# A change to a kernel

A Trainium2 kernel in raw Bass. Each change is traced through the code before it is run; then its result is given, and at the end why.

## The inputs

From the reference program:

~~~python
kernel_name = 'mk_decoder_postln_d2_seqx_r4_166b43'
~~~

The reference program's inputs, by name, type and shape:

~~~text
x: float32 [4, 512, 256]
ctx_768: float32 [4, 1024, 192]
L0_attn_w_attn: float32 [768, 256]
L0_attn_b_attn: float32 [768]
L0_attn_w_proj: float32 [256, 256]
L0_attn_b_proj: float32 [256]
L0_xattn_Wq: float32 [256, 256]
L0_xattn_bq: float32 [256]
L0_xattn_Wk: float32 [256, 192]
L0_xattn_bk: float32 [256]
L0_xattn_Wv: float32 [256, 192]
L0_xattn_bv: float32 [256]
L0_xattn_Wo: float32 [256, 256]
L0_xattn_bo: float32 [256]
L0_ffn_norm_gamma: float32 [256]
L0_ffn_slot_norm_gamma: float32 [256]
L0_ffn_slot_embeds: float32 [8, 128, 256]
L0_ffn_w1: float32 [8, 256, 1024]
L0_ffn_b1: float32 [8, 1024]
L0_ffn_w2: float32 [8, 1024, 256]
L0_ffn_b2: float32 [8, 256]
L1_attn_w_qkv: float32 [256, 768]
L1_attn_w_o: float32 [256, 256]
L1_xattn_wq: float32 [256, 256]
L1_xattn_bq: float32 [256]
L1_xattn_wk: float32 [192, 256]
L1_xattn_bk: float32 [256]
L1_xattn_wv: float32 [192, 256]
L1_xattn_bv: float32 [256]
L1_xattn_wo: float32 [256, 256]
L1_xattn_bo: float32 [256]
L1_ffn_ln1_g: float32 [256]
L1_ffn_ln1_b: float32 [256]
L1_ffn_ln2_g: float32 [256]
L1_ffn_ln2_b: float32 [256]
L1_ffn_Wq: float32 [256, 256]
L1_ffn_bq: float32 [256]
L1_ffn_Wk: float32 [256, 256]
L1_ffn_bk: float32 [256]
L1_ffn_Wv: float32 [256, 256]
L1_ffn_bv: float32 [256]
L1_ffn_Wp: float32 [256, 256]
L1_ffn_bp: float32 [256]
L1_ffn_gate_W: float32 [256, 8]
L1_ffn_gate_b: float32 [8]
L1_ffn_exp_W1: float32 [8, 256, 1024]
L1_ffn_exp_b1: float32 [8, 1024]
L1_ffn_exp_W2: float32 [8, 1024, 256]
L1_ffn_exp_b2: float32 [8, 256]
~~~

## The kernel

This version passes the check below. Parts that the changes do not touch are left out, as marked.

~~~python
import itertools
import math
from contextlib import ExitStack, contextmanager
from dataclasses import dataclass
import concourse.bass as bass
from concourse import mybir
import numpy as np
F32 = mybir.dt.float32
F32R = mybir.dt.float32r
BF16 = mybir.dt.bfloat16
U32 = mybir.dt.uint32
ALU = mybir.AluOpType
ACT = mybir.ActivationFunctionType
AX_X = mybir.AxisListType.X
P = 128
BATCH, SEQ, D = 4, 512, 256
T = BATCH * SEQ
NT = T // P
QT = SEQ // P
DK = D // P
CTX_SEQ, CTX_D = 1024, 192
CT = BATCH * CTX_SEQ
HEADS, HD = 16, 16
GH = 4
GROUPS = HEADS // GH
GD = GH * HD
NG = BATCH * GROUPS
EXPERTS, SLOTS, HID = 8, 128, 1024
HM = HID // P
TILES = 2 * T // P + EXPERTS - 1
# ... lines 31 to 33 left out
def wait_for(eng, sem, count):
    if isinstance(count, int) and count <= 0:
        return
    eng.wait_ge(sem, count)
class Core:
    def __init__(self, nc, ctx, args, out):
        self.nc, self.ctx, self.args, self.out = nc, ctx, args, out
        self.slot_stored = [ctx.enter_context(nc.semaphore(f"slot_stored{i}")) for i in range(8)]
        self.slot_count = [0] * 8
        self.psum = ctx.enter_context(nc.psum_tensor("psum", [P, 8, BANK], F32))
    def sem(self, name):
        sem = self.stage_ctx.enter_context(self.nc.semaphore(name))
        self.stage_sems.append(sem)
        return sem
# ... lines 48 to 59 left out
    def keep(self, name, shape, dt=F32):
        return self.ctx.enter_context(self.nc.sbuf_tensor(name, shape, dt))
    def dram(self, name, shape, dt=F32):
        return self.nc.dram_tensor(name, shape, dt, kind="Internal").ap()
# ... lines 64 to 69 left out
def stage_constants(c):
    nc = c.nc
    c.x_tok = c.keep("x_tok", [P, NT, D])
    c.ident = c.keep("ident", [P, P])
    c.ident_bf = c.keep("ident_bf", [P, P], BF16)
    c.pick = c.keep("pick", [P, 2, P], F32R)
# ... lines 76 to 80 left out
    c.made = c.ctx.enter_context(nc.semaphore("const_made"))
    filled = c.sem("const_filled")
    with (nc.sbuf_tensor("tri_kq", [P, P], BF16) as tri_kq,
          nc.sbuf_tensor("chosen", [P, 2, P], BF16) as chosen, nc.Block() as block):
# ... lines 85 to 134 left out
        def sb(n, shape, dt=F32):
            return ctx.enter_context(nc.sbuf_tensor(f"{name}_{n}", shape, dt))
# ... lines 137 to 144 left out
            keep_tok = sb("rows", [P, tiles, D])
        coef_in, dve, rooted = c.sem(f"{name}_coef_in"), c.sem(f"{name}_dve"), c.sem(f"{name}_rooted")
        rows_ready, turned, evacuated = c.sem(f"{name}_rows_ready"), c.sem(f"{name}_turned"), c.sem(f"{name}_evacuated")
        stored = c.sem(f"{name}_stored")
        passes = int(layernorm) + int(affine is not None)
        rows = keep_tok if (affine or rms) else src
# ... lines 151 to 253 left out
def stage_between(c, name, front=None, layernorm=False, affine=None, rms=None, rows_to=None,
                  project=None, out=None, prefetch=()):
    nc, a = c.nc, c.args
    with ExitStack() as ctx:
        def sb(n, shape, dt=F32):
            return ctx.enter_context(nc.sbuf_tensor(f"{name}_{n}", shape, dt))
        def sem(n):
            return c.sem(f"{name}_{n}")
        CHUNKS = NT // QT
        rows = rows_to if (affine or rms) else c.x_tok
        passes = (["plain"] if layernorm else []) + (["affine"] if affine else [])
# ... lines 265 to 274 stand in the diff
        coefs = list(affine or ()) + ([rms] if rms else [])
        coef = [sb(f"coef{i}", [P, D]) for i in range(len(coefs))]
        squares = sb("squares", [P, 2, D]) if rms else None
        jobs, w_loads, no_bias = [], [], []
        jobs_before = [0] * (CHUNKS + 1)
        def add_jobs(n, what, src, rows_of, tiles, chunk, per):
# ... lines 281 to 315 left out
        stored, base = c.slot_stored, list(c.slot_count)
        halves, out_stored = sem("halves"), sem("out_stored")
        with nc.Block() as block:
            @block.sync
            def _(sp):
                for tile, ap in zip(coef, coefs):
                    sp.dma_start(tile[:, :], ap.partition_broadcast(P)).then_inc(coef_in, 16)
                for dst, src, columns in w_loads:
                    sp.dma_start(dst, src, allow_slow_non_contiguous=columns).then_inc(w_in, 16)
                for dst, src, sem_of in prefetch:
                    sp.dma_start(dst, src).then_inc(sem_of, 16)
                for u, (kind, _, _, _, _, dst, part, first, per) in enumerate(jobs):
                    sp.wait_ge(bank_read, u + 1)
                    b, at = first // per, first % per
                    if kind == "split":
                        row = b * D + part * P
                        sp.dma_start(dst[:, row:row + P, at:at + BANK].rearrange("a p t -> p a t"),
                                     held[:, u % HELD, :, :]).then_inc(stored[u % HELD], 16)
                    else:
                        kt = at // P + 2 * part
# ... lines 336 to 341 stand in the diff
                        sp.dma_start(out[n].rearrange("(q p) d -> p q d", p=P),
                                     rows[:, n * QT:(n + 1) * QT, :]).then_inc(out_stored, 16)
                    sp.wait_ge(out_stored, 16 * CHUNKS)
                for s in range(HELD):
                    c.slot_count[s] += 16 * len(range(s, len(jobs), HELD))
                    wait_for(sp, stored[s], c.slot_count[s])
            @block.gpsimd
# ... lines 349 to 360 stand in the diff
                    for t in range(n * QT, n * QT + QT):
                        wait_for(pe, added, t - 1)
                        for e in range(EXPERTS):
                            ins = pe.matmul(c.psum[:, FRONT_BANK + t % 2, 0:D], front[1][:, e, t, :],
                                            front[2][:, e, t // QT, :], start=e == 0, stop=e == EXPERTS - 1)
# ... lines 366 to 375 left out
                def products(first, end):
                    for u in range(first, end):
# ... lines 378 to 380 left out
                        for half in range(1 if kind == "split" else 2):
                            for k in range(2):
# ... lines 383 to 385 left out
                                else:
                                    t = token + (2 * part + half) * P
                                    ins = pe.matmul(c.psum[:, bank, half * D:(half + 1) * D], src[:, k, t:t + P],
# ... lines 389 to 395 stand in the diff
                        if project:
                            if n == 1:
# ... lines 398 to 401 left out
            def _(act):
                def heads(first, end):
                    for u in range(first, end):
                        kind, _, _, _, b, _, part, _, _ = jobs[u]
                        if kind == "split":
                            act.wait_ge(bank_full, u + 1)
                            if u >= HELD:
                                act.wait_ge(stored[u % HELD], base[u % HELD] + 16 * (u // HELD))
# ... lines 410 to 443 left out
            def _(v):
# ... lines 445 to 493 left out
                def tails(first, end):
                    nonlocal heads
                    for u in range(first, end):
                        kind, _, _, _, b, _, part, _, _ = jobs[u]
                        bank = c.psum[:, JOB_BANK + u % JOB_BANKS, :]
                        if kind == "split":
                            heads += 1
                            v.wait_ge(head_done, heads)
                            v.scalar_tensor_tensor(held[:, u % HELD, 1, :].bitcast(F32R), bank, b[:, part:part + 1],
                                                   held[:, u % HELD, 0, :], ALU.add, ALU.subtract).then_inc(bank_read, 1)
                        else:
                            v.wait_ge(bank_full, u + 1)
                            if u >= HELD:
                                v.wait_ge(stored[u % HELD], base[u % HELD] + 16 * (u // HELD))
                            v.tensor_copy(held[:, u % HELD, 0, :].rearrange("p (g t d) -> p t g d", g=GROUPS, t=2),
# ... lines 509 to 519 stand in the diff
                                                       c.x_tok[:, t, :], ALU.mult, ALU.add
                                                       ).then_inc(added if x else halves, 1)
                        return
                    for t in tiles:
                        v.wait_ge(projected, t + 1)
                        v.tensor_tensor(c.x_tok[:, t, :], c.psum[:, FRONT_BANK + t % 2, 0:D], c.x_tok[:, t, :],
# ... lines 526 to 538 left out
NB = 4
HELD = 4
# ... lines 541 to 579 left out
        pieces = [("xturn", slot, k) for k in range(DK)] + [("bias", slot, 0)]
# ... lines 581 to 596 left out
    pieces = [("oturn", slot, 0), ("oproj", slot, 0), ("oturn", slot, 1), ("stats", slot, 0), ("oproj", slot, 1)]
# ... lines 598 to 600 left out
        pieces = [x for x in pieces if x[0] != "stats"]
# ... lines 602 to 608 left out
    add = [("gate_add", slot, t) for t in range(QT)]
    turn = [("gate_turn", slot, k) for k in range(DK)]
    top = [("gate_top", slot, part) for part in range(4)]
    place = [("gate_place", slot, part) for part in range(3)] + [("gate_send", slot, 0)]
# ... lines 613 to 615 left out
def attention_plan(layers, pieces, contexts):
# ... lines 617 to 627 left out
        whole, at, out = sum(cost for _, cost in events) or 1, 0, []
# ... lines 629 to 632 left out
    def body(n):
# ... lines 634 to 653 left out
        for t in range(steps):
# ... lines 655 to 680 left out
            share(own, t + 1, steps)
        assert not units and not own
    for n in range(-3, groups + 1):
        for event in contexts.get(n, ()):
            plan.append(event)
# ... lines 686 to 692 stand in the diff
    scale = 1.0 / float(HD) ** 0.5
    def layer_of(n):
# ... lines 695 to 721 left out
        for ring, kinds in (("S", S_KINDS), ("U", U_KINDS)):
# ... lines 723 to 727 left out
    with ExitStack() as ctx:
        def sb(n, shape, dt=F32):
            return ctx.enter_context(nc.sbuf_tensor(f"{name}_{n}", shape, dt))
        def sem(n):
            return c.sem(f"{name}_{n}")
# ... lines 733 to 736 left out
        def part_of(whole, at, *shape):
            flat = whole[:, at:at + shape[0] * math.prod(shape[1:])]
            axes = "abc"[:len(shape)]
            return flat.rearrange(f"p ({' '.join(axes)}) -> p {' '.join(axes)}", **dict(zip(axes, shape)))
# ... lines 741 to 756 left out
        oT, xT = sb("oT", [P, 2, DK, P]), sb("xT", [P, DK, SEQ])
        CTX_WORDS, HELD_WORDS = 2 * 2 * CTX_SEQ, HELD * 2 * BANK
        held = part_of(up_flat, CTX_WORDS, HELD, 2, BANK) if gate else sb("held", [P, HELD, 2, BANK])
        masked = sb("masked", [P, 2, SEQ])
        whole = [sb(f"whole{i}", [P, BANK]) for i in range(2)]
# ... lines 762 to 773 left out
            rows = sb("rows", [P, QT, D])
# ... lines 775 to 789 left out
        for i, layer in enumerate(layers):
# ... lines 791 to 821 left out
            if layer.affine:
                for j, key in enumerate(("gain", "add")):
# ... lines 824 to 830 stand in the diff
                          (gate_b[:, :], a["L1_ffn_gate_b"].partition_broadcast(P), False),
                          (gate_gain[:, :], a["L1_ffn_ln2_g"].partition_broadcast(P), False),
# ... lines 833 to 835 left out
            logits, top = sb("logits", [P, QT, E]), sb("top", [P, QT, 8])
            top_at, top_f = sb("top_at", [P, QT, 8], U32), sb("top_f", [P, QT, 8])
            number, less, region = sb("number", [P, TILES]), sb("less", [P, E, E]), sb("region", [P, E])
            tri, ones = sb("tri", [P, P], BF16), sb("ones", [P, P], BF16)
            lead, ratio, total = sb("lead", [P, NT]), sb("ratio", [P, NT]), sb("total", [P, NT])
            pick, both = [sb(f"pick{x}", [P, NT, E]) for x in range(2)], sb("both", [P, NT, E], BF16)
            earlier = sb("earlier", [P, NT + 1, E], BF16)
            rank_at, picked, place_f = sb("rank_at", [P, QT, E]), sb("picked", [P, QT, E]), sb("place_f", [P, 2, NT])
# ... lines 844 to 857 stand in the diff
        v_in = [sem(f"v_in{i}") for i in range(2)]
        stored = [sem(f"stored{i}") for i in range(HELD)]
# ... lines 860 to 862 left out
        ring_full = {"S": sem("score_ring_full"), "U": sem("unit_ring_full")}
        ring_read = {"S": sem("score_ring_read"), "U": sem("unit_ring_read")}
# ... lines 865 to 909 left out
        with nc.Block() as block:
            @block.sync
            def _(sp):
# ... lines 913 to 943 left out
                        sp.wait_ge(ring_full["S"], ring_at["S"][("scores", n - NB, (layer_of(n - NB).key_tiles - 1, 1)), 1] + 1)
# ... lines 945 to 992 left out
                def load_down():
                    last = layer_of(NGT - 1).key_tiles - 1
                    for n, freed in ((NGT - 4, (0,)), (NGT - 3, (1, 4)), (NGT - 2, (2,)), (NGT - 1, (3, 5)), (None, (6, 7))):
# ... lines 996 to 999 left out
                        for e in freed:
                            sp.dma_start(gate["down"][:, e, :, :], a["L1_ffn_exp_W2"][e].rearrange("(m p) n -> p m n", p=P)
                                         ).then_inc(gate["down_in"], 16)
# ... lines 1003 to 1021 left out
                    elif event in held_at:
                        store(event)
                for i in range(HELD):
# ... lines 1025 to 1030 stand in the diff
                for tile in no_bias + [shift[:, :, :]]:
                    pool.memset(tile, 0.0).then_inc(cleared, 1)
                for tile in v_aug:
                    pool.memset(tile[:, :, :, :], 1.0).then_inc(cleared, 1)
                pool.wait_ge(cleared, len(no_bias) + 3)
# ... lines 1036 to 1041 stand in the diff
                    pool.iota(less[:, :, :], [[1, E], [-1, E]], base=0, channel_multiplier=0,
# ... lines 1043 to 1048 stand in the diff
                    pool.affine_select(out=tri[:, :], in_=ones[:, :], compare_op=ALU.is_gt, fill=0.0, base=0,
                                       pattern=[[1, P]], channel_multiplier=-1).then_inc(gate_numbers, 1)
                def augment(n):
# ... lines 1052 to 1058 left out
                    pool.tensor_tensor(v_aug[n % 2][:, 0:kt, :, 0:HD],
                                       v_raw[n % 2][:, 0:kt, :].rearrange("p t (j d) -> p t j d", d=HD),
                                       own.to_broadcast([P, kt, GH, HD]), ALU.add).then_inc(augmented, 1)
# ... lines 1062 to 1111 left out
                def apply(slot):
                    done = norm_at[slot]
                    if slot == applied_late:
                        return
                    pool.wait_ge(aggregated, QT * (done + 1))
# ... lines 1117 to 1120 left out
                    for t in range(QT):
                        pool.tensor_scalar(x_of(slot)[:, t, :], x_of(slot)[:, t, :], mean_var[:, t, 0:1], rstd[:, t:t + 1],
                                           ALU.subtract, ALU.mult).then_inc(applied, 1)
# ... lines 1124 to 1130 left out
                def gate_send(slot):
                    b = slot % BATCH
                    pool.wait_ge(gate_placed, b + 1)
# ... lines 1134 to 1139 stand in the diff
                            pool.indirect_dma_start(gate["rows_dram"][:, :], bass.IndirectOffsetOnAxis(ap=at, axis=0),
# ... lines 1141 to 1146 stand in the diff
                    newton(slot_root[:, :], EXPERTS, slot_inverted)
                def tail(event):
# ... lines 1149 to 1151 left out
                    pool.tensor_tensor(held[:, at % HELD, 1, :], whole[split_at[event] % 2][:, :], held[:, at % HELD, 0, :],
                                       ALU.subtract).then_inc(tail_done, 1)
# ... lines 1154 to 1458 left out
            def _(v):
# ... lines 1460 to 1556 left out
                        v.scalar_tensor_tensor(soft["rows"][:, e, :], soft["rows"][:, e, :], slot_root[:, e:e + 1], slot_gain[:, :],
                                               ALU.mult, ALU.mult).then_inc(slot_ready, 1)
                def rms_row(slot, t, scale):
                    v.scalar_tensor_tensor(soft["rows"][:, slot % BATCH * QT + t, :], x_of(slot)[:, t, :], scale[:, t:t + 1],
                                           rms_gain[:, :], ALU.mult, ALU.mult).then_inc(spread, 1)
# ... lines 1562 to 1585 left out
                def gate_do(ins, wait=True):
                    nonlocal gate_steps
                    ins.then_inc(gate_step, 1)
                    gate_steps += 1
                    if wait:
                        v.wait_ge(gate_step, gate_steps)
# ... lines 1592 to 1659 left out
                def gate_place(event):
# ... lines 1661 to 1668 left out
                    v.tensor_copy(place[:, :, tiles], place_f[:, :, tiles]).then_inc(gate_placed, 1)
                    if b == BATCH - 1:
                        gate_tiles()
                def gate_tiles():
# ... lines 1673 to 1678 left out
                    last = last_tile[:, :].unsqueeze(1).to_broadcast([P, TILES, E])
                    gate_do(v.tensor_tensor(past[:, :, :], last, number[:, :].unsqueeze(2).to_broadcast([P, TILES, E]), ALU.is_le))
                    gate_do(v.tensor_reduce(owner[:, :], past[:, :, :], axis=AX_X, op=ALU.add))
                    gate_do(v.tensor_scalar(owner[:, :], owner[:, :], float(E - 1), None, ALU.min))
                    gate_do(v.tensor_copy(expert_of[:, :], owner[:, :]), wait=False)
                    gate_do(v.tensor_tensor(past[:, :, :], past[:, :, :], last, ALU.mult))
                    gate_do(v.tensor_reduce(begun[:, :], past[:, :, 0:E - 1], axis=AX_X, op=ALU.max))
# ... lines 1686 to 1697 stand in the diff
                    v.tensor_tensor(share[:, :, 1], ratio[:, :], share[:, :, 0], ALU.mult).then_inc(gate_done, 1)
                    v.wait_ge(gate_done, 1)
                def pre_step(event):
                    kind, slot, _ = event
                    done = pre_at[slot]
                    gain, add = weights[slots[slot].name, "gain"], weights[slots[slot].name, "add"]
                    if kind == "pre_scale":
                        wait_weights(v, slot)
                        v.wait_ge(pre_inverted, done + 1)
# ... lines 1707 to 1713 left out
                    else:
                        v.wait_ge(pre_done, QT * (done + 1))
                        for t in range(QT):
                            v.tensor_tensor(rows[:, t, :], rows[:, t, :], add[:, :], ALU.add).then_inc(rows_ready, 1)
# ... lines 1718 to 1764 left out
        def sb(n, shape, dt=F32):
            return ctx.enter_context(nc.sbuf_tensor(f"{name}_{n}", shape, dt))
        up = [sb(f"up{i}", [P, DK, HID]) for i in range(2)]
# ... lines 1768 to 1786 left out
                def body(e, pair, r):
                    wait_for(sp, s_down, tiles * (e - 1))
                    one = bass.ds(e, 1)
                    sp.dma_start(up[r][:, :, :], w1[one, :, :].rearrange("o (k p) n -> p (o k) n", p=P)).then_inc(up_in[r], 16)
                    sp.dma_start(up_bias[r][:, :], b1[one, :, :].rearrange("o p m -> p (o m)")).then_inc(up_in[r], 16)
                    sp.dma_start(down[r][:, :, :], w2[one, :, :].rearrange("o (m p) n -> p (o m) n", p=P)).then_inc(down_in[r], 16)
                    wait_for(sp, s_read, tiles * (e - 1))
                    sp.dma_start(down_bias[r][:, :], b2[one, :].rearrange("o n -> (o n)").partition_broadcast(P)
                                 ).then_inc(down_in[r], 16)
# ... lines 1796 to 1798 left out
                def body(e, pair, r):
                    pe.wait_ge(up_in[r], (pair + 1) * per_load)
                    for m in range(HM):
                        wait_for(pe, s_gelu, e * HM + m - UP_BANKS + 1)
                        for k in range(DK):
                            ins = pe.matmul(c.psum[:, m % UP_BANKS, :], up[r][:, k, m * P:(m + 1) * P],
                                            tokens_of(e, k), start=k == 0, stop=k == DK - 1)
                        ins.then_inc(s_up, 1)
                    pe.wait_ge(down_in[r], (pair + 1) * per_load)
                    for t in range(tiles):
                        wait_for(pe, s_read, (e - 1) * tiles + t + 1)
                        for m in range(HM):
                            if t == 0:
                                pe.wait_ge(s_gelu, e * HM + m + 1)
                            ins = pe.matmul(c.psum[:, 4 + t, 0:D], hidden[:, m, t * P:(t + 1) * P],
                                            down[r][:, m, :], start=m == 0, stop=m == HM - 1)
                        ins.then_inc(s_down, 1)
# ... lines 1816 to 1818 left out
                def body(e, pair, r):
                    act.wait_ge(up_in[r], (pair + 1) * per_load)
                    wait_for(act, s_down, e * tiles)
                    for m in range(HM):
                        act.wait_ge(s_up, e * HM + m + 1)
                        act.activation(hidden[:, m, :], c.psum[:, m % UP_BANKS, :], ACT.Gelu,
                                       bias=up_bias[r][:, m:m + 1]).then_inc(s_gelu, 1)
# ... lines 1826 to 1828 left out
                def body(e, pair, r):
                    v.wait_ge(down_in[r], (pair + 1) * per_load)
                    for t in range(tiles):
                        v.wait_ge(s_down, e * tiles + t + 1)
                        v.tensor_tensor(eo[:, bass.ds(e, 1), t, :], c.psum[:, 4 + t, 0:D].unsqueeze(1),
                                        down_bias[r][:, :].unsqueeze(1), ALU.add).then_inc(s_read, 1)
# ... lines 1835 to 1838 left out
        def keep(n, shape):
            return ctx.enter_context(nc.sbuf_tensor(f"soft_{n}", shape, F32))
# ... lines 1841 to 1848 left out
def stage_soft_routes(c, h_tok, slot_T, slots_T, combine):
    nc = c.nc
    with ExitStack() as ctx:
        def sb(n, shape, dt=F32):
            return ctx.enter_context(nc.sbuf_tensor(f"route_{n}", shape, dt))
        def sem(n):
            return c.sem(f"route_{n}")
# ... lines 1856 to 1859 left out
        soft = [i for i, job in enumerate(jobs) if job[0] != "slots"]
        place = {i: n for n, i in enumerate(soft)}
        DEEP, TURN_BANK = 3, 6
# ... lines 1863 to 1878 left out
        with nc.Block() as block:
# ... lines 1880 to 1951 left out
            def _(act):
# ... lines 1953 to 1969 left out
                def slots(i):
                    _, b, k = jobs[i]
                    act.wait_ge(s_full, i + 1)
                    pair = 2 * (i % DEEP)
# ... lines 1974 to 1976 left out
                for i in range(len(jobs) + 2):
                    if i in place:
                        exps(i)
                    if i - 2 in place:
                        evacuate(i - 2)
# ... lines 1982 to 1996 stand in the diff
    with ExitStack() as ctx:
        def sb(n, shape, dt=F32):
            return ctx.enter_context(nc.sbuf_tensor(f"routed_{n}", shape, dt))
        def sem(n):
            return c.sem(f"routed_{n}")
        bias = sb("bias", [P, EXPERTS * HM])
        rows = [sb(f"rows{i}", [P, D]) for i in range(2)]
# ... lines 2004 to 2009 stand in the diff
        hidden = [x.rearrange("p t (k n) -> p (t k) n", n=P) for x in quarter[2:]]
        result = [sb(f"result{i}", [P, D]) for i in range(2)]
        rows_in, stored = [sem(f"rows_in{i}") for i in range(2)], [sem(f"stored{i}") for i in range(2)]
        bias_in, x_turned, x_read, up_full = sem("bias_in"), sem("x_turned"), sem("x_read"), sem("up_full")
        raw_read, h_turned, gelu_done = sem("raw_read"), sem("h_turned"), sem("gelu_done")
        y_full, y_read = sem("y_full"), sem("y_read")
        FIRST, PAIRS = 5, (TILES - 1 - 5) // 2
        def tile_at(s, pair, lag):
            t = s - lag
            if isinstance(pair, int) and not 0 <= t < TILES:
                return None
            return t + pair * 2, t % 2, t // 2 + pair
        def for_steps(eng, body):
            for s in range(FIRST):
                body(s, 0)
            with eng.Fori(0, PAIRS) as pair:
                for r in range(2):
                    body(FIRST + r, pair)
            for s in range(FIRST + 2 * PAIRS, TILES + 3):
                body(s, 0)
        def weights_of(eng, t):
            return eng.value_load(expert_of[0:1, bass.ds(t, 1)], min_val=0, max_val=EXPERTS - 1)
        def rows_of(eng, t):
            return eng.value_load(row_of[0:1, bass.ds(t, 1)], min_val=0, max_val=EXPERTS * T - P)
        with nc.Block() as block:
            @block.sync
            def _(sp):
                def load(at):
                    t, r, _ = at
                    wait_for(sp, x_turned, t - 1)
                    sp.dma_start(rows[r][:, :], rows_dram[bass.ds(rows_of(sp, t), P), :]).then_inc(rows_in[r], 16)
# ... lines 2041 to 2056 stand in the diff
                    if at := tile_at(s, pair, 0):
                        t, r, before = at
                        pe.wait_ge(rows_in[r], (before + 1) * 16)
                        wait_for(pe, x_read, t)
                        for k in range(DK):
                            ins = pe.transpose(c.psum[:, X_BANK, k * P:(k + 1) * P], rows[r][:, k * P:(k + 1) * P],
                                               c.ident[:, :])
                        ins.then_inc(x_turned, 1)
                    if at := tile_at(s, pair, 1):
                        t, r, _ = at
                        e = weights_of(pe, t)
                        pe.wait_ge(x_read, t + 1)
                        for h in range(HALVES):
                            wait_for(pe, raw_read, (t - 1) * HALVES + h + 1)
                            for k in range(DK):
                                ins = pe.matmul(c.psum[:, UP_BANK + h, :], rows_T[r][:, k, :],
                                                up[:, bass.ds(e, 1), k, h * BANK:(h + 1) * BANK].rearrange("p o n -> p (o n)"),
                                                start=k == 0, stop=k == DK - 1)
                            ins.then_inc(up_full, 1)
                    if at := tile_at(s, pair, 2):
                        t, r, _ = at
                        for h in range(HALVES):
                            pe.wait_ge(raw_read, t * HALVES + h + 1)
                            wait_for(pe, gelu_done, (t - 1) * HM + (h + 1) * PER)
                            for m in range(PER):
                                ins = pe.transpose(c.psum[:, TURN_BANK + h, m * P:(m + 1) * P],
                                                   raw[r][:, (h * PER + m) * P:(h * PER + m + 1) * P], c.ident[:, :])
                            ins.then_inc(h_turned, 1)
                    if at := tile_at(s, pair, 3):
                        t, r, _ = at
                        e = weights_of(pe, t)
                        wait_for(pe, y_read, t - 1)
                        pe.wait_ge(gelu_done, (t + 1) * HM)
                        for m in range(HM):
                            ins = pe.matmul(c.psum[:, DOWN_BANK + r, 0:D], hidden[r][:, m, :],
                                            down[:, bass.ds(e, 1), m, :].rearrange("p o n -> p (o n)"),
                                            start=m == 0, stop=m == HM - 1)
                        ins.then_inc(y_full, 1)
# ... lines 2095 to 2106 left out
            def _(v):
                def body(s, pair):
                    if at := tile_at(s, pair, 0):
                        t, r, _ = at
                        v.wait_ge(x_turned, t + 1)
                        wait_for(v, up_full, (t - 1) * HALVES)
                        v.tensor_copy(rows_T[r][:, :, :].rearrange("p k n -> p (k n)"),
                                      c.psum[:, X_BANK, 0:D]).then_inc(x_read, 1)
                    if at := tile_at(s, pair, 1):
                        t, r, _ = at
                        wait_for(v, h_turned, (t - 1) * HALVES)
                        for h in range(HALVES):
                            v.wait_ge(up_full, t * HALVES + h + 1)
                            v.tensor_copy(raw[r][:, h * BANK:(h + 1) * BANK], c.psum[:, UP_BANK + h, :]).then_inc(raw_read, 1)
                    if at := tile_at(s, pair, 3):
                        t, r, before = at
                        v.wait_ge(y_full, t + 1)
                        wait_for(v, stored[r], before * 16)
                        e = weights_of(v, t)
                        v.wait_ge(down_bias_in, 16)
                        v.tensor_tensor(result[r][:, :], c.psum[:, DOWN_BANK + r, 0:D],
                                        down_bias[:, bass.ds(e, 1), :].rearrange("p o d -> p (o d)"), ALU.add).then_inc(y_read, 1)
# ... lines 2129 to 2144 stand in the diff
                    if at := tile_at(s, pair, 2):
                        t, r, _ = at
                        e = weights_of(act, t)
                        wait_for(act, y_full, t - 1)
                        for m in range(HM):
                            if m % PER == 0:
                                act.wait_ge(h_turned, t * HALVES + m // PER + 1)
                            act.activation(hidden[r][:, m, :], c.psum[:, TURN_BANK + m // PER, m % PER * P:(m % PER + 1) * P],
                                           ACT.Gelu, bias=bias[:, bass.ds(e * HM + m, 1)]).then_inc(gelu_done, 1)
# ... lines 2154 to 2156 left out
def build(nc, args, out):
    with ExitStack() as ctx:
# ... lines 2159 to 2165 left out
        a0 = Attention("a0", True, (w[:, 0:D], bias[0:D]), (w[:, D:2 * D], bias[D:2 * D]), (w[:, 2 * D:], bias[2 * D:]),
                       (a["L0_attn_w_proj"], a["L0_attn_b_proj"]), parts=drams("a0", SEQ))
        wq, wk, wv, bq, bk, bv, wo, bo = (a[f"L0_xattn_{x}"] for x in ("Wq", "Wk", "Wv", "bq", "bk", "bv", "Wo", "bo"))
        c0 = Attention("c0", False, (wq, bq), (wk, bk), (wv, bv), (wo, bo), context=True, parts=drams("c0", CTX_SEQ), scaled=True)
        pieces = {-3: front_pieces(a0, 0, "x") + FIRST_LOADS[:2],
                  -2: front_pieces(a0, 1, "x") + FIRST_LOADS[2:5] + [("weights", 0, 0), ("load", 3, 0)]}
# ... lines 2172 to 2174 left out
        contexts = {-1: [("context", BATCH, 0), ("context", BATCH + 1, 0)]}
# ... lines 2176 to 2190 left out
        soft_ctx = ctx.enter_context(ExitStack())
        c.rows = soft_ctx.enter_context(nc.sbuf_tensor("soft_rows_kept", [P, NT, D], F32))
        c.xT = soft_ctx.enter_context(nc.sbuf_tensor("soft_xT_kept", [P, DK, T], F32))
        slot_T = soft_ctx.enter_context(nc.sbuf_tensor("soft_slot_T", [P, DK, EXPERTS * SLOTS], F32))
        rows_dram = c.dram("expert_rows", (EXPERTS * T, D))
# ... lines 2196 to 2202 stand in the diff
        q_dram, k_dram, v_dram = a1.parts
        soft_moe(c, "soft", slot_T, after=dict(layernorm=True, project=(((w[:, 0:D], None, q_dram), (w[:, D:2 * D], None, k_dram)),
                                                                (w[:, 2 * D:], v_dram))))
        soft_ctx.close()
        block_in = c.dram("block_in", (BATCH, SEQ, D))
# ... lines 2208 to 2212 left out
        pieces = {-3: FIRST_LOADS + [("weights", 0, 0)]}
        contexts = {-2: [("context", BATCH, 0), ("context", BATCH + 1, 0)]}
# ... lines 2215 to 2220 left out
        for b in range(BATCH):
# ... lines 2222 to 2238 left out
            measure, scale, add, turn, logits, top, rank, place = gate_pieces(slot)
# ... lines 2240 to 2245 left out
            elif b < BATCH - 1:
                pieces[first + 1] = pieces.get(first + 1, []) + output_pieces(a2, slot) + measure
                pieces[first + 2] = scale + [REST] + add + [REST] + turn
                pieces[first + 3] = logits + top + [REST] + rank + place
            else:
                pieces[first] = output_pieces(a2, slot) + measure + scale + add + turn + logits + top + rank + place
        contexts[GROUPS] = [("gate_weights", 0, 0)]
        for e in range(EXPERTS):
            contexts[2 * NG + BATCH + 3 + e] = [("up", e, 0)]
# ... lines 2255 to 2261 stand in the diff
            gate["ks"] = [shared.enter_context(nc.sbuf_tensor(f"second_k{i}", [P, 2, CTX_SEQ], F32R)) for i in range(NB)]
            gate["qs"] = [shared.enter_context(nc.sbuf_tensor(f"second_q{i}", [P, 2, SEQ], F32R)) for i in range(NB)]
            gate["probs"] = [shared.enter_context(nc.sbuf_tensor(f"second_p{i}", [P, GH, SEQ], F32)) for i in range(2)]
        gate["down"] = kept.enter_context(nc.sbuf_tensor("routed_down", [P, EXPERTS, HM, D], F32))
        gate["up_in"] = ctx.enter_context(nc.semaphore("routed_up_in"))
        gate["down_in"] = ctx.enter_context(nc.semaphore("routed_down_in"))
        stage_attentions(c, "second", [a1, c1, a2], pieces, contexts, gate=gate)
        token_moe(c, block_in, dict(layernorm=True, out=out), gate)
# ... lines 2270 to 2311 left out
~~~

## The check

Each version is built for the chip and then run in the instruction-level simulator with its race detector on. The run must end, and the outputs must be finite and agree with the reference within bounds. A version can fail by a data race, a semaphore race, a deadlock, NaN or inf, wrong values, a read of memory that it has not written, or a refusal by the build. The simulator fills memory that was never written with NaN and refuses most reads of bytes that still belong to an earlier tile.

## Change 1, to the kernel above

~~~diff
--- before.py
+++ after.py
@@ -265,10 +265,10 @@
         normed = bool(passes or rms)
         TURN_BANK, FRONT_BANK, JOB_BANK = 0, 2, 4
         HELD = 4 if front and front[0] == "combine" else 8
-        if front and front[0] == "gather":
-            _, share, place, results_dram = front
+        if front and front[0] == "shares":
+            _, share, results_dram = front
             gathered = sb("gathered", [P, NT, 2, D])
-            got = [sem(f"got{t}") for t in range(NT)]
+            got = [sem(f"got{n}") for n in range(CHUNKS)]
         if normed:
             stats, mean_var = sb("stats", [P, NT, 6]), sb("mean_var", [P, 2, NT, 2])
             root, rstd = sb("root", [P, 2, NT]), sb("rstd", [P, 2, NT])
@@ -336,6 +336,12 @@
                         sp.dma_start(dst[b * GROUPS:(b + 1) * GROUPS, :, kt:kt + 2, :].rearrange("g p t d -> p g (t d)"),
                                      held[:, u % HELD, 0, :].rearrange("p (g m) -> p g m", g=GROUPS)
                                      ).then_inc(stored[u % HELD], 16)
+                if front and front[0] == "shares":
+                    for n in range(CHUNKS):
+                        for x in range(2):
+                            at = x * T + n * SEQ
+                            sp.dma_start(gathered[:, n * QT:(n + 1) * QT, x, :],
+                                         results_dram[at:at + SEQ, :].rearrange("(q p) d -> p q d", p=P)).then_inc(got[n], 16)
                 if out is not None:
                     for n in range(CHUNKS):
                         sp.wait_ge(rows_ready, QT * (n + 1))
@@ -349,12 +355,6 @@
             def _(pool):
                 for tile in no_bias:
                     pool.memset(tile[:, :], 0.0).then_inc(zeroed, 1)
-                if front and front[0] == "gather":
-                    for t in range(NT):
-                        for x in range(2):
-                            pool.indirect_dma_start(gathered[:, t, x, :], None, results_dram[:, :],
-                                                    bass.IndirectOffsetOnAxis(ap=place[:, x, t:t + 1], axis=0)
-                                                    ).then_inc(got[t], 16)
             @block.tensor
             def _(pe):
                 def combine_of(n):
@@ -389,7 +389,7 @@
                                                     w[:, k, :], start=k == 0, stop=k == 1)
                         ins.then_inc(bank_full, 1)
                 for n in range(CHUNKS + 1):
-                    if n < CHUNKS and front and front[0] != "gather":
+                    if n < CHUNKS and front and front[0] != "shares":
                         combine_of(n)
                     if n and out is None:
                         turn_rows(n - 1)
@@ -509,11 +509,11 @@
                                           bank.rearrange("p (t g d) -> p t g d", t=2, g=GROUPS)).then_inc(bank_read, 1)
                 def add_front(n):
                     tiles = range(n * QT, n * QT + QT)
-                    if front[0] == "gather":
+                    if front[0] == "shares":
                         for x in range(2):
                             for t in tiles:
                                 if x == 0:
-                                    v.wait_ge(got[t], 32)
+                                    v.wait_ge(got[n], 32)
                                 else:
                                     v.wait_ge(halves, t + 1)
                                 v.scalar_tensor_tensor(c.x_tok[:, t, :], gathered[:, t, x, :], share[:, t, x:x + 1],
@@ -686,7 +686,7 @@
         body(n)
     return slots, plan
 @staged
-def stage_attentions(c, name, layers, pieces, contexts, soft=None, gate=None, fills=()):
+def stage_attentions(c, name, layers, pieces, contexts, soft=None, gate=None, fills=(), home_fill=None):
     nc, a = c.nc, c.args
     slots, plan = attention_plan(layers, pieces, contexts)
     NGT = GROUPS * len(slots)
@@ -824,7 +824,7 @@
                     tile = weights[layer.name, key] = vector_tile(f"{layer.name}_{key}")
                     loads.append((tile[:, :], layer.affine[j].partition_broadcast(P), False))
         if gate:
-            E, NUMBERS = EXPERTS, 6
+            E, NUMBERS = EXPERTS, 7
             gate_w, gate_b = sb("gate_w", [P, DK, E]), sb("gate_b", [P, E])
             gate_gain, gate_shift = sb("gate_gain", [P, D]), sb("gate_shift", [P, D])
             gate_loads = [(gate_w[:, :, :], a["L1_ffn_gate_W"].rearrange("(k p) e -> p k e", p=P), False),
@@ -844,14 +844,14 @@
             count, over, tiles_of = sb("count", [P, E]), sb("over", [P, E, NT]), sb("tiles_of", [P, E])
             part, last_tile, past = sb("part", [P, E, E]), sb("last_tile", [P, E]), part_of(masked[:, :, :].rearrange("p a b -> p (a b)"), 0, TILES, E)
             owner, begun = sb("owner", [P, TILES]), sb("begun", [P, TILES])
-            wide = part_of(masked[:, :, :].rearrange("p a b -> p (a b)"), TILES * E, NT, E)
-            moved, place = sb("moved", [P, NT]), sb("place", [P, 2, NT], U32)
-            share, result_at, expert_of, row_of = (gate[x] for x in ("share", "result_at", "expert_of", "row_of"))
+            share, place, home, expert_of, row_of = (gate[x] for x in ("share", "place", "home", "expert_of", "row_of"))
             gate_in, gate_numbers, gate_step = sem("gate_in"), sem("gate_numbers"), sem("gate_step")
             gate_aggregated, gate_inverted, gate_rows = sem("gate_aggregated"), sem("gate_inverted"), sem("gate_rows")
             gate_based, gate_rooted = sem("gate_based"), sem("gate_rooted")
             gate_masked, gate_placed, gate_sent, gate_exp = sem("gate_masked"), sem("gate_placed"), sem("gate_sent"), sem("gate_exp")
-            gate_done = sem("gate_done")
+            gate_done, home_sent = sem("gate_done"), sem("home_sent")
+        if home_fill:
+            astray, astray_made = sb("astray", [P, P], U32), sem("astray_made")
         own_in, later_in, cleared = sem("own_in"), sem("later_in"), sem("cleared")
         ctx_in = [sem(f"ctx_in{i}") for i in range(2)]
         stack_in = [sem(f"stack_in{i}") for i in range(NB)]
@@ -1025,6 +1025,10 @@
                     wait_for(sp, stored[i], 16 * len(range(i, len(held_at), HELD)))
                 for dst, src, done in fills:
                     sp.dma_start(dst, src).then_inc(done, 16)
+                if home_fill:
+                    dst, done = home_fill
+                    sp.wait_ge(astray_made, 1)
+                    sp.dma_start(dst, astray[:, :]).then_inc(done, 16)
             @block.gpsimd
             def _(pool):
                 blank = blanks + ([t[CREST:P, 1, :] for t in ctx_T] if has_context else [])
@@ -1036,6 +1040,8 @@
                 for tile in blank:
                     pool.memset(tile, 0.0).then_inc(cleared, 1)
                 pool.wait_ge(cleared, CLEARED)
+                if home_fill:
+                    pool.iota(astray[:, :], [[1, P]], base=2 * T, channel_multiplier=0).then_inc(astray_made, 1)
                 if gate:
                     pool.iota(number[:, :], [[1, TILES]], base=0, channel_multiplier=0,
                               allow_small_or_imprecise_dtypes=True).then_inc(gate_numbers, 1)
@@ -1043,6 +1049,7 @@
                               allow_small_or_imprecise_dtypes=True).then_inc(gate_numbers, 1)
                     pool.iota(region[:, :], [[T, E]], base=0, channel_multiplier=0,
                               allow_small_or_imprecise_dtypes=True).then_inc(gate_numbers, 1)
+                    pool.iota(home[:, :, :], [[T, 2], [P, NT]], base=0, channel_multiplier=1).then_inc(gate_numbers, 1)
                     pool.memset(ones[:, :], 1.0).then_inc(gate_numbers, 1)
                     pool.memset(earlier[:, 0, :], 0.0).then_inc(gate_numbers, 1)
                     pool.wait_ge(gate_numbers, NUMBERS - 1)
@@ -1134,6 +1141,7 @@
                     pool.wait_ge(gate_rows, QT * (b + 1))
                     if b == 0:
                         pool.wait_ge(gate["rows_filled"], 16 * E)
+                        pool.wait_ge(gate["home_filled"], 16)
                     for t in range(QT):
                         for x in range(2):
                             at = place[:, x, b * QT + t:b * QT + t + 1]
@@ -1141,6 +1149,12 @@
                                                     rows[:, t, :], None).then_inc(gate_sent, 16)
                     if b == BATCH - 1:
                         pool.wait_ge(gate_sent, 16 * 2 * NT)
+                        pool.wait_ge(home_sent, 16 * 2 * (NT - QT))
+                        return
+                    for t in range(b * QT, (b + 1) * QT):
+                        for x in range(2):
+                            pool.indirect_dma_start(gate["home_dram"][:, :], bass.IndirectOffsetOnAxis(ap=place[:, x, t:t + 1], axis=0),
+                                                    home[:, x, t:t + 1], None).then_inc(home_sent, 16)
                 def root_slots():
                     pool.wait_ge(slot_done, 2 * EXPERTS + 2)
                     step(pool.tensor_scalar(near[:, 0, 0:EXPERTS], slot_root[:, :], SLOT_LEAST, None, ALU.max))
@@ -1686,12 +1700,6 @@
                     gate_do(v.tensor_tensor(begun[:, :], number[:, :], begun[:, :], ALU.subtract))
                     gate_do(v.tensor_scalar(begun[:, :], begun[:, :], float(NT - 1), float(P), ALU.min, ALU.mult))
                     gate_do(v.scalar_tensor_tensor(row_of[:, :], owner[:, :], float(T), begun[:, :], ALU.mult, ALU.add), wait=False)
-                    gate_do(v.tensor_tensor(last_tile[:, :], last_tile[:, :], tiles_of[:, :], ALU.subtract))
-                    gate_do(v.scalar_tensor_tensor(last_tile[:, :], last_tile[:, :], float(P), region[:, :], ALU.mult, ALU.subtract))
-                    for x in range(2):
-                        gate_do(v.tensor_tensor(wide, pick[x][:, :, :], last_tile[:, :].unsqueeze(1).to_broadcast([P, NT, E]), ALU.mult))
-                        gate_do(v.tensor_reduce(moved[:, :], wide, axis=AX_X, op=ALU.add))
-                        gate_do(v.tensor_tensor(result_at[:, x, :], place_f[:, x, :], moved[:, :], ALU.add))
                     v.wait_ge(gate_exp, 1)
                     gate_do(v.tensor_scalar(total[:, :], ratio[:, :], 1.0, None, ALU.add))
                     gate_do(v.reciprocal(share[:, :, 0], total[:, :]))
@@ -1982,15 +1990,15 @@
                     if i < len(jobs) and i not in place:
                         slots(i)
 def token_moe(c, block_in, after, gate):
-    results_dram = c.dram("expert_results", (TILES * P, D))
+    results_dram = c.dram("expert_results", (2 * T + P, D))
     stage_routed_experts(c, gate, block_in, results_dram)
     gate["weights"].close()
-    stage_between(c, "last", front=("gather", gate["share"], gate["result_at"], results_dram), **after)
+    stage_between(c, "last", front=("shares", gate["share"], results_dram), **after)
 @staged
 def stage_routed_experts(c, gate, block_in, results_dram):
     nc, a = c.nc, c.args
     up, up_in, down, down_in = (gate[x] for x in ("up", "up_in", "down", "down_in"))
-    expert_of, row_of, rows_dram = (gate[x] for x in ("expert_of", "row_of", "rows_dram"))
+    expert_of, row_of, rows_dram, home_dram = (gate[x] for x in ("expert_of", "row_of", "rows_dram", "home_dram"))
     HALVES = HID // BANK
     PER = BANK // P
     X_BANK, UP_BANK, TURN_BANK, DOWN_BANK = 0, 1, 3, 5
@@ -2004,6 +2012,8 @@
         rows_T = [sb(f"rows_T{i}", [P, DK, P]) for i in range(2)]
         space, residual = sb("space", [P, NT, D]), sb("residual", [P, NT, D])
         down_bias = sb("down_bias", [P, EXPERTS, D])
+        home = [sb(f"home{i}", [P, 1], U32) for i in range(2)]
+        home_sent, home_in = sem("home_sent"), [sem(f"home_in{i}") for i in range(2)]
         residual_in, down_bias_in, twice = sem("residual_in"), sem("down_bias_in"), sem("twice")
         quarter = [space[:, QT * i:QT * (i + 1), :] for i in range(NT // QT)]
         raw = [x.rearrange("p t d -> p (t d)") for x in quarter[:2]]
@@ -2041,16 +2051,23 @@
                 def body(s, pair):
                     if ahead := tile_at(s, pair, -1):
                         load(ahead)
-                    if done := tile_at(s, pair, 3):
-                        t, r, _ = done
-                        sp.wait_ge(y_read, t + 1)
-                        sp.dma_start(results_dram[bass.ds(t * P, P), :], result[r][:, :]).then_inc(stored[r], 16)
+                    if at := tile_at(s, pair, 2):
+                        t, r, before = at
+                        wait_for(sp, stored[r], before * 16)
+                        sp.dma_start(home[r][:, :], home_dram[bass.ds(rows_of(sp, t), P), :]).then_inc(home_in[r], 16)
                 load(tile_at(0, 0, 0))
                 sp.dma_start(bias[:, :].rearrange("p (e m) -> p e m", m=HM),
                              a["L1_ffn_exp_b1"].rearrange("e p m -> p e m")).then_inc(bias_in, 16)
-                for_steps(sp, body)
-                for r in range(2):
-                    sp.wait_ge(stored[r], 16 * ((TILES + 1 - r) // 2))
+                for s in range(2):
+                    body(s, 0)
+                sp.wait_ge(home_sent, 16 * 2 * QT)
+                for s in range(2, FIRST):
+                    body(s, 0)
+                with sp.Fori(0, PAIRS) as pair:
+                    for r in range(2):
+                        body(FIRST + r, pair)
+                for s in range(FIRST + 2 * PAIRS, TILES + 3):
+                    body(s, 0)
             @block.tensor
             def _(pe):
                 def body(s, pair):
@@ -2129,16 +2146,36 @@
                 for_steps(v, body)
             @block.gpsimd
             def _(pool):
+                def body(s, pair):
+                    if done := tile_at(s, pair, 3):
+                        t, r, before = done
+                        pool.wait_ge(home_in[r], (before + 1) * 16)
+                        pool.wait_ge(y_read, t + 1)
+                        pool.wait_ge(home_sent, 16 * 2 * QT)
+                        pool.indirect_dma_start(results_dram[:, :], bass.IndirectOffsetOnAxis(ap=home[r][:, :], axis=0),
+                                                result[r][:, :], None).then_inc(stored[r], 16)
+                for t in range(NT - QT, NT):
+                    for x in range(2):
+                        pool.indirect_dma_start(home_dram[:, :], bass.IndirectOffsetOnAxis(ap=gate["place"][:, x, t:t + 1], axis=0),
+                                                gate["home"][:, x, t:t + 1], None).then_inc(home_sent, 16)
                 pool.dma_start(down_bias[:, :, :].rearrange("p e d -> p (e d)"),
                                a["L1_ffn_exp_b2"].rearrange("e d -> (e d)").partition_broadcast(P)).then_inc(down_bias_in, 16)
-                pool.wait_ge(y_read, 2)
+                for s in range(FIRST):
+                    body(s, 0)
                 for b in range(BATCH):
                     pool.dma_start(residual[:, b * QT:(b + 1) * QT, :], block_in[b].rearrange("(q p) d -> p q d", p=P)
                                    ).then_inc(residual_in, 16)
+                with pool.Fori(0, PAIRS) as pair:
+                    for r in range(2):
+                        body(FIRST + r, pair)
                 pool.wait_ge(residual_in, 16 * BATCH)
-                for t in range(NT):
-                    pool.tensor_tensor(c.x_tok[:, t, :], c.x_tok[:, t, :], residual[:, t, :], ALU.add).then_inc(twice, 1)
+                for s in range(FIRST + 2 * PAIRS, TILES + 3):
+                    for t in range((s - FIRST - 2 * PAIRS) * QT, min(NT, (s - FIRST - 2 * PAIRS + 1) * QT)):
+                        pool.tensor_tensor(c.x_tok[:, t, :], c.x_tok[:, t, :], residual[:, t, :], ALU.add).then_inc(twice, 1)
+                    body(s, 0)
                 pool.wait_ge(twice, NT)
+                for r in range(2):
+                    pool.wait_ge(stored[r], 16 * ((TILES + 1 - r) // 2))
             @block.scalar
             def _(act):
                 def body(s, pair):
@@ -2196,7 +2233,10 @@
         rows_filled = ctx.enter_context(nc.semaphore("rows_filled"))
         x_rows = a["x"].rearrange("b s d -> (b s) d")
         fills = [(rows_dram[e * T:(e + 1) * T, :], x_rows, rows_filled) for e in range(EXPERTS)]
-        stage_attentions(c, "first", [a0, c0], pieces, contexts, fills=fills, soft=dict(rows=c.rows, xT=c.xT, slot_T=slot_T))
+        home_dram = c.dram("row_home", (EXPERTS * T, 1), U32)
+        home_filled = ctx.enter_context(nc.semaphore("home_filled"))
+        home_fill = (home_dram.rearrange("(p n) o -> p (n o)", p=P), home_filled)
+        stage_attentions(c, "first", [a0, c0], pieces, contexts, fills=fills, home_fill=home_fill, soft=dict(rows=c.rows, xT=c.xT, slot_T=slot_T))
         w = a["L1_attn_w_qkv"]
         a1 = Attention("a1", True, (None, None), (None, None), (None, None), (a["L1_attn_w_o"], None), projected=True,
                        parts=drams("a1", SEQ))
@@ -2255,7 +2295,9 @@
         kept = ctx.enter_context(ExitStack())
         gate = dict(rows_dram=rows_dram, rows_filled=rows_filled, weights=kept)
         gate["share"] = c.keep("routed_share", [P, NT, 2])
-        gate["result_at"] = c.keep("routed_result_at", [P, 2, NT], U32)
+        gate["home_dram"], gate["home_filled"] = home_dram, home_filled
+        gate["home"] = c.keep("routed_home", [P, 2, NT], U32)
+        gate["place"] = c.keep("routed_place", [P, 2, NT], U32)
         gate["expert_of"], gate["row_of"] = c.keep("routed_expert_of", [P, TILES], U32), c.keep("routed_row_of", [P, TILES], U32)
         gate["up"] = kept.enter_context(nc.sbuf_tensor("routed_up", [P, EXPERTS, DK, HID], F32))
         with ExitStack() as shared:
~~~

### Trace

1. The hunks in order.
 - `stage_between`: front "gather" becomes "shares"; `got` goes from NT to CHUNKS semaphores.
 - SP gains plain loads of `gathered` from `results_dram`; the Pool indirect gathers go.
 - PE condition and DVE `add_front` follow: `got[n]`, 32.
 - `stage_attentions` gains `home_fill`; NUMBERS goes from 6 to 7.
 - `wide`, `moved`, `result_at` go; `place` and `home` come from `gate`; new `home_sent`, `astray`, `astray_made`.
 - SP stores `astray` to `home_dram`; Pool makes `astray` and `home` by iota.
 - `gate_send` waits for `home_filled` and scatters `home` for batches 0 to 2.
 - `gate_tiles` loses the result-address steps.
 - `results_dram` goes from TILES*P to 2T+P rows.
 - Routed stage: new `home[r]`, `home_in`, `home_sent`; SP loads homes; Pool scatters results by home.
 - `build` allocates `home_dram` and the kept tiles.

2. Constants: T=2048, NT=16, QT=4, CHUNKS=4, EXPERTS=8, TILES=32+7=39, FIRST=5, PAIRS=(39-1-5)//2=16. `home_dram` has 16384 rows of one U32; `"(p n) o -> p (n o)"` gives [128,128], matching `astray`. Row r receives 2T + (r mod 128), so 4096 to 4223, inside the 2T+P=4224 result rows. A 128-aligned tile gets 128 distinct defaults. That meets the rule of the Trainium skill's DMA page that scatter indices be unique within one DMA.

3. Is `home` the address the last stage reads? The iota gives x*2048 + t*128 + p. The load uses `at = x*T + n*SEQ` with "(q p) d -> p q d": row x*2048 + n*512 + q*128 + p, and t=4n+q. They match for chunk 0 and for chunk 3 (t=15: 1920+p). Two loads per chunk give 32 on `got[n]`. The loads in SP and the two DVE passes close on those counts.

4. Is `gate_numbers` right? Before the wait stand number, less, region, home, ones and earlier: six, equal to NUMBERS-1. The affine select makes seven. Pool's own wait also covers `home` before its first indirect send; `astray_made` covers `astray` before SP reads it. Both iotas run on GpSimd over SBUF, which is legal there.

5. Are defaults and sends ordered? SP fills with `home_filled` +16, and `gate_send` at b==0 waits 16 on that semaphore, which is kept outside the stage. Batches 0, 1, 2 each send 8 DMAs: 24*16=384. The last batch waits 16*2*(16-4)=384. The final batch's homes go in the routed stage: t=12..15, x=0,1, giving 8*16=128=16*2*QT, waited by SP before its step 2, where tile 0's home is first loaded. `place` of that batch was waited through `gate_placed`. This closes.

6. Do removed DVE steps leave an orphan? `row_of` carries `wait=False`, but the next printed gated step, on `total`, waits `gate_steps`, which includes it. `region` and `tiles_of` lose only the printed uses. Nothing printed still reads `result_at`. Kept SBUF grows by a few hundred bytes per partition; no total can be formed.

7. SP and Pool loops. SP at step 2 loads home 0 (r=0, before=0); at 3 home 1; at 4 home 2 waits `stored[0]`>=16. In the Fori, s=5 gives t=3+2*pair, r=1, before=1+pair. After the loop s=37..41: homes 35..38, then None at 41. Pool covers tiles 0,1 in s<5, 2..33 in the loop, 34..38 after. Final counts are 20*16 and 19*16, as (40-r)//2 gives. Row loads run one step ahead, and the `stored` wait at step s concerns tile s-4, whose rows were loaded long before; no cycle appears.

8. Can the semaphores be met by other increments? The next `home_in[r]` load comes after `stored[r]` of the scatter two tiles back, which Pool issued after its own wait. The next increment of `stored[r]` needs `home_in[r]` (after SP's wait) and `y_read` (after DVE's wait). Overwriting `home[r]` waits `stored[r]`; overwriting `result[r]` waits `stored[r]` too. SBUF reuse closes.

9. The residual adds: s-37 = 0..4 gives t 0..3, 4..7, 8..11, 12..15, then an empty range: 16 `twice` increments. `residual_in` 64 is waited before. Closed.

10. Who writes a result row twice? Each (x, token) has one place, so rows 0..4095 are written once. Rows 4096..4223 are shared by every unfilled slot of every tile. Which tiles have unfilled slots? Counts sum to 4096, so real tiles number 32 to 39. With the spares, `owner` is clamped by `ALU.min` to E-1, and `begun` runs on in expert 7's region, so a spare tile is wholly unfilled. Padding over the 39 tiles is always 39*128-4096=896 slots. For counts near an ordinary spread about 36 tiles are real, so tiles 36, 37, 38 would all carry defaults 4096..4223, each naming exactly the same rows.

11. Is scatter t ordered after scatter t-1? Pool's waits before scatter 38 are `home_in[0]`>=320, `y_read`>=39 and `home_sent`>=128. `home_in[0]` for tile 38 follows `stored[0]`>=304, which is scatter 36. `y_read` 39 follows DVE's `wait_for(v, stored[r], before * 16)`, again scatter 36. SP had also waited `stored[1]` for tile 37's home, but with before=18, meaning scatter 35. No chain reaches scatter 37's completion. The final `stored[1]` wait comes after scatter 38 is issued.

12. Does the common Pool queue order them? The Trainium skill's DMA page states that two DMAs through the same engine are not ordered in their writes, and that only the full completion count gives order. So scatters 37 and 38 write DRAM rows 4096..4223 with nothing between them. That the rows are never read removes a wrong value but not the write-write conflict. The old store `results_dram[bass.ds(t * P, P), :]` gave each tile its own rows and had none. Sends in `gate_send` also run unordered, but their places are distinct.

13. Could the collision be missing for these inputs? Only if no two neighbouring tiles have an unfilled slot at the same in-tile position. Padding sits at each expert's tail, and two spare tiles in a row suffice; they exist whenever at most 37 tiles are real. That is likely, though the routing counts are not printed. One remaining doubt is whether the detector resolves an indirect DMA's rows and counts two writes from one queue as unordered.

14. Weighing: addresses, counts, deadlock and SBUF reuse all close. The 4-byte [P,1] home load is a minor build risk. The one fault left is the shared spare rows, written by consecutive scatters that alternate between two semaphores. The forecast is a data race in DRAM on `results_dram` rows from 2T, met in the routed stage; a pass remains possible if the detector does not see it.

Verdict before the run: it fails with a data race (chance of passing: 42 in 100).

### Result

The version failed with a data race.

~~~text
RaceCondition: Single-core race (core 0)
WRITE(expert_results) without proper synchronization with prior op WRITE(expert_results) that updates routed_stored0 to 16, but this WRITE only waited on routed_stored0 >= 0. Both are SDMA packets (numbered per (queue, engine) ring, over the whole run, in the order their producers registered them): prior is packet #65 on SWDGE queue 0 (qPoolDynamic) engine 3; current is packet #66 on SWDGE queue 0 (qPoolDynamic) engine 3: same ring (engine 3), but no packet from #65 up to (not including) #66 carries DMB or WB, and a bit on the later packet itself orders nothing before it. Remedy: DMB or WB on  [cut]
Prior Instruction I-34756 :  PL DMACopy out=[dt.float32@expert_results_set:[[256, 4224], [1, 256]]] in=[dt.float32@routed_result0_set:[[256, 128], [1, 256]], dt.uint32@routed_home0_set:[[1, 128], [1, 1]], R[Pool_last_index_34754]] queue=qPoolDynamic mode=Copy oob_is_err=True cce_op=AluOpType.bypass single_packet=False ant_dge_precooked=False  update:S[routed_stored0]+=16
Current Instruction I-34762 :  PL DMACopy out=[dt.float32@expert_results_set:[[256, 4224], [1, 256]]] in=[dt.float32@routed_result1_set:[[256, 128], [1, 256]], dt.uint32@routed_home1_set:[[1, 128], [1, 1]], R[Pool_last_index_34760]] queue=qPoolDynamic mode=Copy oob_is_err=True cce_op=AluOpType.bypass single_packet=False ant_dge_precooked=False  update:S[routed_stored1]+=16
~~~

## Trying a fix

Steps 11 and 12 found it. The message shows it already at tiles 0 and 1: the prior scatter raises `routed_stored0` to 16, the current one waited only for 0; packets #65 and #66 share engine 3's ring. Pool must await the other parity's full count, `(before + r) * 16`.

~~~diff
--- before.py
+++ after.py
@@ -2151,4 +2151,5 @@
                         t, r, before = done
                         pool.wait_ge(home_in[r], (before + 1) * 16)
+                        wait_for(pool, stored[1 - r], (before + r) * 16)
                         pool.wait_ge(y_read, t + 1)
                         pool.wait_ge(home_sent, 16 * 2 * QT)
~~~

Tile 2k then waits for k scatters on `stored[1]`, tile 2k+1 for k+1 on `stored[0]`, so every scatter follows its predecessor's full completion. Tile 0 waits for nothing, and tile 38 waits for 19*16. Pool issued each awaited scatter earlier, so no cycle arises, and the next increment of that semaphore follows the wait. Spare tiles with clamped rows are ordered as well. A hidden race around `home_dram` or in the last stage remains the risk. Chance of passing: 85 in 100.

The patched version passed the check.

The pass confirms that waiting for the previous scatter's count removes the reported race; it does not isolate which rows met, and the patched version was not run on a chip. The patch orders the writes that the check reports; by the code it changes no result that the last stage reads. It also orders tiles whose rows are all distinct, giving up the overlap of neighbouring result scatters. "Pool must await" is too strong: spare rows that no two unordered scatters share would also serve, but clamped spare tiles need care.

## Why change 1 failed

The Trainium skill's DMA page gives the rule: a queue does not order the writes of two DMAs, and only the full completion count does. Before the change, `results_dram[bass.ds(t * P, P), :]` gave every tile its own rows, so neighbouring stores needed no order. After it, unfilled slots of different tiles all send their rows to 4096 and up, and no wait stood between neighbouring scatters. By the code the last stage reads only rows 0 to 4095, each holding its own token's result, so a chip's output should not suffer (not run).

On a chip. Only the checker objects to this; by the code and the pages no harm to the result on a chip follows (not run).

The trace in hindsight. The forecast was right, and steps 11 and 12 hold. Step 10 goes too far in calling every spare tile wholly unfilled: `begun` is clamped to NT - 1, so a spare tile can repeat the last tile of expert 7's region, and if that tile is filled its real rows are written again, with the same values. Step 6 overstates the kept SBUF: `home` and `place` replace `result_at`, a growth of 128 bytes per partition. The pair traced was tiles 37 and 38, while the failure came at tiles 0 and 1, earlier in the same pattern. Step 10's "about 36 tiles are real" was a guess at the routing. The result settles one half of step 13's doubt: two indirect writes on one queue do count as unordered. That the checker compares actual rows is only likely: the scatters of `home` have no waits between them and pass. If it does, tiles 0 and 1 both had unfilled slots, and the routing was not near the ordinary spread of step 10.

To carry over. When a change turns disjoint stores into indirect scatters with shared dummy rows, check that any two scatters that can name the same row are ordered by a wait for the full completion count of the first, or give them different dummy rows. The check objects to such a pair even if those rows are never read.
